# Aggregation phase reworked: two 512-row chunks per pipeline step, four-slot row and one-hot buffers, paired bucket registers, reordered Scalar and Vector work

A Trainium2 kernel in raw Bass, reviewed for correctness before it was run.

## The reference

~~~python
import numpy as np
import jax
import jax.numpy as jnp
def _softmax(x, axis=-1):
    return jax.nn.softmax(x, axis=axis)
def _gelu(x):
    return jax.nn.gelu(x, approximate=True)
def _silu(x):
    return jax.nn.silu(x)
def _sigmoid(x):
    return jax.nn.sigmoid(x)
def _layernorm(x, axis=-1, eps=1e-05):
    m = jnp.mean(x, axis=axis, keepdims=True)
    v = jnp.var(x, axis=axis, keepdims=True)
    return (x - m) / jnp.sqrt(v + eps)
def _scatter_add(tgt, idx, src, axis=0):
    return tgt.at[idx].add(src)
def _segment_sum(src, seg, n):
    return jax.ops.segment_sum(src, seg, n)
kernel_name = 'mk_gnn_preln_d1_gnn_r8_563013'
def setup_inputs(seed: int=0):
    np.random.seed(seed)
    _w = jnp.asarray
    def _rec_inputs():
        import jax
        import jax.numpy as jnp
        _gk = jax.random.key(seed)
        x = -0.000202 + 1 * jax.random.normal(jax.random.fold_in(_gk, 1), (12500, 128), jnp.float32)
        _s = jax.random.randint(jax.random.fold_in(_gk, 2), (200000,), 0, 12500, jnp.int32)
        _d = jax.random.randint(jax.random.fold_in(_gk, 3), (200000,), 0, 12500, jnp.int32)
        _loop = jnp.arange(12500, dtype=jnp.int32)
        src = jnp.concatenate([_s, _d, _loop])
        dst = jnp.concatenate([_d, _s, _loop])
        _o = jnp.argsort(dst, stable=True)
        src = src[_o]
        dst = dst[_o]
        edge_attr_64 = 0.000189758 + 1.00013 * jax.random.normal(jax.random.fold_in(_gk, 11), (412500, 64), jnp.float32)
        return (x, src, dst, edge_attr_64)
    x, src, dst, edge_attr_64 = _rec_inputs()
    def _L0_gnn_setup():
        import jax, jax.numpy as jnp
        import numpy as np
        N_NODES = 6250
        N_EDGES = 100000
        F_NODE = 128
        F_EDGE = 64
        MSG = 32
        key = jax.random.key(seed)
        k1, k2, k3, k4, k5, k6, k7 = jax.random.split(key, 7)
        node_features = jax.random.normal(k1, (N_NODES, F_NODE), dtype=jnp.float32)
        edge_node_indices = jax.random.randint(k2, (2, N_EDGES), 0, N_NODES, dtype=jnp.int64)
        edge_features = jax.random.normal(k3, (N_EDGES, F_EDGE), dtype=jnp.float32)
        edge_in = 2 * F_NODE + F_EDGE
        node_in = F_NODE + MSG
        W_edge = jax.random.uniform(k4, (edge_in, MSG), dtype=jnp.float32, minval=-1.0, maxval=1.0) / np.sqrt(edge_in)
        b_edge = jax.random.uniform(k5, (MSG,), dtype=jnp.float32, minval=-1.0, maxval=1.0) / np.sqrt(edge_in)
        W_node = jax.random.uniform(k6, (node_in, F_NODE), dtype=jnp.float32, minval=-1.0, maxval=1.0) / np.sqrt(node_in)
        b_node = jax.random.uniform(k7, (F_NODE,), dtype=jnp.float32, minval=-1.0, maxval=1.0) / np.sqrt(node_in)
        return {'node_features': node_features, 'edge_node_indices': edge_node_indices, 'edge_features': edge_features, 'W_edge': W_edge, 'b_edge': b_edge, 'W_node': W_node, 'b_node': b_node}
    _L0_gnn_all = _L0_gnn_setup()
    _L0_gnn_in = {k: v for k, v in _L0_gnn_all.items() if k in ('W_edge', 'b_edge', 'W_node', 'b_node')}
    del _L0_gnn_all
    return {'x': x, 'src': src, 'dst': dst, 'edge_attr_64': edge_attr_64, 'L0_gnn_W_edge': _L0_gnn_in['W_edge'], 'L0_gnn_b_edge': _L0_gnn_in['b_edge'], 'L0_gnn_W_node': _L0_gnn_in['W_node'], 'L0_gnn_b_node': _L0_gnn_in['b_node']}
def reference(x, src, dst, edge_attr_64, L0_gnn_W_edge, L0_gnn_b_edge, L0_gnn_W_node, L0_gnn_b_node):
    import jax
    import jax.numpy as jnp
    def _L0_gnn_ref(node_features, edge_node_indices, edge_features, W_edge, b_edge, W_node, b_node):
        import jax, jax.numpy as jnp
        import numpy as np
        N_NODES = 6250
        N_EDGES = 100000
        F_NODE = 128
        F_EDGE = 64
        MSG = 32
        node0 = edge_node_indices[0]
        node1 = edge_node_indices[1]
        message_input = jnp.concatenate([node_features[node0], node_features[node1], edge_features], axis=1)
        messages = jax.nn.relu(message_input @ W_edge + b_edge)
        msg_sums = jax.ops.segment_sum(messages, node0, num_segments=node_features.shape[0])
        node_input = jnp.concatenate([node_features, msg_sums], axis=1)
        return jax.nn.relu(node_input @ W_node + b_node)
    edge_index = jnp.stack([src, dst])
    h = jnp.maximum(_layernorm(x, axis=-1), 0.0)
    x = x + _L0_gnn_ref(h, edge_index, edge_attr_64, L0_gnn_W_edge, L0_gnn_b_edge, L0_gnn_W_node, L0_gnn_b_node)
    return x
_drawn_inputs = setup_inputs
def setup_inputs(seed=0):
    import zlib
    import numpy as np
    out = dict(_drawn_inputs(seed))
    spreads = {}
    factors = {'L0_gnn_b_node': 2.749}
    for name, (base, spread) in spreads.items():
        noise = np.random.default_rng([zlib.crc32(name.encode()), seed]).standard_normal(out[name].shape)
        drawn = base * np.exp(spread * noise) if base else spread * noise
        out[name] = jnp.asarray(drawn.astype(out[name].dtype))
    for name, factor in factors.items():
        out[name] = (out[name] * factor).astype(out[name].dtype)
    return out
~~~

## The kernel before

This version passed the check below.

Parts that the change does not touch are left out, as marked.

~~~python
import concourse.bass as bass
from concourse import mybir
from contextlib import ExitStack
def gnn_layer(nc, x, src, dst, ef, w_edge, b_edge, w_node, b_node, y):
    f32, bf16, i32 = mybir.dt.float32, mybir.dt.bfloat16, mybir.dt.int32
    ALU = mybir.AluOpType
    ACT = mybir.ActivationFunctionType
    AX = mybir.AxisListType.X
    ds = bass.ds
    P = 128
    N, F = x.shape
    E, FE = ef.shape
    M = w_edge.shape[1]
    J = 4
    T = P * J
    NS = -(-E // T)
    LAST0 = E - T
    SEEN = (NS * T - E) // J
    assert (NS * T - E) % J == 0 and NS % 2 == 0
    SB = -(-NS // P)
    NB = -(-N // P)
    NTAIL = N - (NB - 1) * P
    NS2 = -(-(E // T + NB + 1) // 8) * 8
    assert NS2 * T >= E + NB * (T - 1)
    ROWS = NS2 * T
    RW = M + 1
    SPARE = NB
    CB = 14
    NC = NB // CB
    assert NC * CB == NB
    WC = F + 2 * M
    FG = 4
    NG = -(-NB // FG)
    rows = nc.dram_tensor("edge_rows", (ROWS, RW), f32, kind="Internal").ap()
    b_parts = nc.dram_tensor("b_parts", ((NB + 1) * P, 3 * M), bf16, kind="Internal").ap()
    b_rows = nc.dram_tensor("b_rows", (NB * P, M), f32, kind="Internal").ap()
    bucket_dram = nc.dram_tensor("bucket_of", (1, P * 8), i32, kind="Internal").ap()
    ctx = ExitStack()
    with ctx:
        def sb(name, shape, dt, where=ctx):
            return where.enter_context(nc.sbuf_tensor(name, shape, dt))
        def sem(name):
            return ctx.enter_context(nc.semaphore(name))
        psum = ctx.enter_context(nc.psum_tensor("psum", [P, 8, 512], f32))
# ... lines 45 to 82 left out
        with ExitStack() as tmp:
# ... lines 84 to 98 left out
            REST = NS - 1 - (SB - 1) * P
            block = tmp.enter_context(nc.Block())
            @block.sync
            def _(sp):
# ... lines 103 to 111 left out
                sp.wait_ge(bucket_out, 16)
                sp.dma_start(bucket_row[:, :], bucket_dram).then_inc(bucket_in, 16)
                sp.wait_ge(bucket_in, 16)
            @block.gpsimd
            def _(pool):
# ... lines 117 to 126 left out
                pool.memset(identf[:, :], 0.0).then_inc(consts, 1)
                pool.iota(iota_i[:, :], pattern=[[1, P]], base=0, channel_multiplier=0).then_inc(consts, 1)
                pool.iota(part_i[:, :], pattern=[[0, 1]], base=0, channel_multiplier=1).then_inc(consts, 1)
                pool.iota(sidx_i[:, :], pattern=[[1, 8]], base=0, channel_multiplier=8).then_inc(consts, 1)
                pool.wait_ge(consts, 9)
                for m in (ident, identf):
# ... lines 133 to 137 left out
            def _(dve):
                n = [0]
                def link(ins, signal=None):
                    if signal is not None:
                        ins.then_inc(signal, 1)
                        dve.wait_ge(signal, 1)
                        return
                    n[0] += 1
# ... lines 146 to 148 left out
                dve.wait_ge(consts, 12)
                v.tensor_copy(iota[:, :], iota_i[:, :]).then_inc(cast, 1)
                v.tensor_copy(iotaf[:, :], iota_i[:, :]).then_inc(cast, 1)
                v.tensor_copy(partf[:, :], part_i[:, :]).then_inc(cast, 1)
# ... lines 153 to 170 left out
                for b in range(SB):
                    dve.wait_ge(cols_t, b + 1)
                    v.tensor_copy(dst_col[:, b * P:(b + 1) * P, :],
                                  psum[:, 4 + b % 2, :].rearrange("p (j s) -> p s j", j=J)).then_inc(dcols_out, 1)
                dve.wait_ge(flag_mm, 1)
                link(v.tensor_scalar(viol[:, :], psum[:, 6, 0:1], 1.0, None, ALU.min))
# ... lines 177 to 182 left out
                with dve.Fori(0, NB) as h:
                    v.tensor_scalar(junk, flat, iotaf[:, ds(h, 1)], 0.0, ALU.is_equal, ALU.add,
                                    accum_out=part_counts[:, ds(h, 1)]).then_inc(counted, 1)
                    dve.wait_ge(counted, h + 1)
                dve.wait_ge(count_mm, 1)
# ... lines 188 to 200 left out
            def _(pe):
                pe.wait_ge(consts, 12)
                pe.wait_ge(idx_rows, 1)
                for b in range(SB):
# ... lines 205 to 207 left out
                    for bank, row, idn in ((0, hi_row, ident), (2, lo_row, ident), (4, t1[:, :, :].bitcast(f32), identf)):
                        for j in range(J):
                            out = psum[:, 4 + b % 2, j * P:(j + 1) * P] if bank == 4 else psumb[:, bank + b % 2, j * P:(j + 1) * P]
                            last = nc.tensor.transpose(out, row[:, b, :].rearrange("s (p j) -> s j p", j=J)[:, j, :], idn[:, :])
                    last.then_inc(cols_t, 1)
                pe.wait_ge(viol_ready, 1)
                nc.tensor.matmul(psum[:, 6, 0:1], ones[:, :], violb[:, :], start=True, stop=True).then_inc(flag_mm, 1)
                pe.wait_ge(counted, NB)
                nc.tensor.matmul(psum[:, 7, 0:NB], onesf[:, :], part_counts[:, :], start=True, stop=True).then_inc(count_mm, 1)
            @block.scalar
            def _(act):
# ... lines 219 to 224 left out
                for q in range(FG):
                    act.dma_start(w_sum[q * M:(q + 1) * M, q, :], w_node[F:F + M, :]).then_inc(weights_in, 16)
                act.dma_start(bias[:, 0:F], b_node.unsqueeze(0).broadcast_to([P, F])).then_inc(weights_in, 16)
                act.dma_start(bias[:, F + M:WC], b_edge.unsqueeze(0).broadcast_to([P, M])).then_inc(weights_in, 16)
                act.wait_ge(consts, 1)
                reps = ROWS * RW // (P * 1243)
                act.dma_start(rows.rearrange("r c -> (r c)").rearrange("(p a c) -> p a c", p=P, c=1243),
                              filler[:, :].unsqueeze(1).broadcast_to([P, reps, 1243])).then_inc(filled, 16)
                for b in range(SB):
                    act.wait_ge(cols_t, b + 1)
                    for bank, col in ((0, hi_col), (2, lo_col)):
                        nc.scalar.copy(col[:, b * P:(b + 1) * P, :],
                                       psumb[:, bank + b % 2, 0:T].rearrange("p (j s) -> p s j", j=J)).then_inc(cols_out, 1)
        x_in = [sem("x_in0"), sem("x_in1")]
        row_sum, mean, centred, sq_done = sem("row_sum"), sem("mean"), sem("centred"), sem("sq_done")
# ... lines 240 to 244 left out
        with ExitStack() as tmp:
# ... lines 246 to 257 left out
            def _(sp):
                def load(c, k, whole):
                    r0 = c * (CB * P)
                    sp.dma_start(xb[:, k, 0:CB - 1, :],
                                 x[ds(r0, (CB - 1) * P), :].rearrange("(b p) f -> p b f", p=P)).then_inc(x_in[k], 16)
                    n = P if whole else NTAIL
                    sp.dma_start(xb[0:n, k, CB - 1, :], x[ds(r0 + (CB - 1) * P, n), :]).then_inc(x_in[k], 16)
                def store(c):
                    sp.wait_ge(tabs_done, 4 * (c + 1))
# ... lines 267 to 279 left out
            def _(pool):
                pool.memset(a_tab[:, NB, :, :], 0.0).then_inc(spare_clear, 1)
                pool.memset(bst[:, 0, :, :], 0.0).then_inc(spare_clear, 1)
                pool.wait_ge(spare_clear, 2)
# ... lines 284 to 286 left out
            def _(dve):
                v = nc.vector
                dve.wait_ge(spare_out, 16)
                with dve.Fori(0, NC) as c:
                    xs = xb[:, ds(c % 2, 1), :, :].rearrange("p o b f -> p (o b) f")
                    def done(ins, signal):
                        ins.then_inc(signal, 1)
                        dve.wait_ge(signal, c + 1)
                    def bc(i):
                        return stat[:, i, :].unsqueeze(2).broadcast_to([P, CB, F])
# ... lines 297 to 319 left out
                    for t in range(3):
                        v.tensor_copy(bst[:, :, t, :], abp[:, t, :, M:2 * M])
                        last = v.tensor_copy(a_tab[:, ds(c * CB, CB), t, :], abp[:, t, :, 0:M])
                    last.then_inc(tabs_done, 4)
                    dve.wait_ge(tabs_done, 4 * (c + 1))
            @block.tensor
            def _(pe):
                pe.wait_ge(weights_in, 16 * (5 + FG + 2))
                with pe.Fori(0, NC) as c:
                    pe.wait_ge(h_ready, c + 1)
                    def transpose(b):
                        if b >= 2:
                            pe.wait_ge(ht_out, c * CB + (b - 1))
                        nc.tensor.transpose(psum[:, b % 2, 0:P], hn[:, b, :], identf[:, :]).then_inc(ht_t, 1)
                    transpose(0)
                    for b in range(CB):
# ... lines 336 to 344 left out
            def _(act):
                a = nc.scalar
                with act.Fori(0, NC) as c:
# ... lines 348 to 351 left out
                    for b in range(CB):
                        act.wait_ge(ht_t, c * CB + (b + 1))
                        if b >= 2:
                            act.wait_ge(node_mm, c * CB + (b - 1))
                        a.activation(ht[:, b % 2, :], psum[:, b % 2, 0:P], ACT.Relu).then_inc(ht_out, 1)
                    act.wait_ge(node_out, (c + 1) * CB)
                    a.copy(abp[:, 0, :, :], ab[:, :, :]).then_inc(part_h, 1)
                    act.wait_ge(part_r, c + 1)
                    a.copy(abp[:, 1, :, :], rest[:, :, :]).then_inc(part_m, 1)
        ef_in = [sem("ef_in0"), sem("ef_in1")]
        bw_in = [sem("bw_in0"), sem("bw_in1")]
# ... lines 363 to 369 left out
        with ExitStack() as tmp:
# ... lines 371 to 382 left out
            block = tmp.enter_context(nc.Block())
            def in_pairs(eng, step):
                for k in range(2):
                    step(0, k)
# ... lines 387 to 398 left out
            def _(sp):
                def step(i, k):
# ... lines 401 to 404 left out
                    sp.dma_start(eft_in[:, k, :, :].rearrange("p j f -> p (j f)"),
                                 ef[ds(e0, T), :].rearrange("(p j) f -> p (j f)", j=J)).then_inc(ef_in[k], 16)
                    first = sp.value_load(dst[ds(e0, 1)].rearrange("(a b) -> a b", a=1), min_val=0, max_val=N - 1)
                    if later:
                        sp.wait_ge(pre, t - 1)
                    sp.dma_start(bwin[:, k, :, :].rearrange("p t m -> p (t m)"), b_parts[ds(first, P), :]).then_inc(bw_in[k], 16)
                in_pairs(sp, step)
            @block.gpsimd
            def _(pool):
# ... lines 414 to 416 left out
                def step(i, k, general):
                    t = 2 * i + k
                    later = not (isinstance(i, int) and i == 0)
                    if general:
                        if later:
                            pool.wait_ge(rec_ready, t - 1)
                        pool.tensor_copy(gidx[:, k, :], dst_col[:, ds(t, 1), :].rearrange("p o j -> p (o j)")).then_inc(gidx_ready, 1)
                        pool.wait_ge(gidx_ready, t + 1)
                        pool.sem_inc(pool_turns, 1)
# ... lines 426 to 435 left out
                    for j in range(J):
                        pool.indirect_dma_start(out=rows[:, :], out_offset=bass.IndirectOffsetOnAxis(ap=pos[:, k, j:j + 1], axis=0),
                                                in_=rec[:, k, j, :], in_offset=None,
                                                bounds_check=ROWS - 1, oob_is_err=False).then_inc(scattered[k], 16)
                flag = pool.value_load(general_i[0:1, 0:1], min_val=0, max_val=1)
                with pool.If(flag != 0):
# ... lines 442 to 448 left out
            def _(pe):
                te = nc.tensor
                def spread(i, k):
# ... lines 452 to 458 left out
                    for q in range(2):
                        last = te.transpose(psum[:, k, q * P:(q + 1) * P],
                                            eft_in[:, k, 2 * q:2 * q + 2, :].rearrange("p j f -> p (j f)"), identf[:, :])
                    last.then_inc(ef_t, 1)
                    if later:
                        pe.wait_ge(window, t - 1)
                    te.matmul(psum[:, 2 + k, :], ident[:, ds(t % P, 1)].broadcast_to([P, P]),
                              rel_row[:, ds(t // P, 1), :].rearrange("s o e -> s (o e)"), start=True, stop=True).then_inc(rel_bc, 1)
                def step(i, k):
                    t = 2 * i + k
# ... lines 469 to 473 left out
                    if later:
                        pe.wait_ge(ranks_read, t - 1)
                    te.matmul(cum[:, 0:J * NB], upper[:, :], h, start=True, stop=False)
                    te.matmul(cum[:, J * NB:(J + 1) * NB], ones[:, :], h[:, (J - 1) * NB:], start=False, stop=False)
                    te.matmul(cum[:, NB:J * NB], ones[:, :], h[:, 0:(J - 1) * NB], start=False, stop=False)
                    for d in range(2, J + 1):
                        last = te.matmul(cum[:, d * NB:(J + 1) * NB], ones[:, :], h[:, 0:(J + 1 - d) * NB], start=False, stop=d == J)
                    last.then_inc(ranks, 1)
                    out = psum[:, 6 + k, 0:J * M]
                    pe.wait_ge(ef_out, t + 1)
                    if later:
                        pe.wait_ge(rec_ready, t - 1)
                    for q in range(2):
                        te.matmul(out[:, q * 2 * M:(q + 1) * 2 * M], eft[:, k, q * P:(q + 1) * P], w_ef[:, :], start=q == 0, stop=False)
                    pe.wait_ge(window, t + 1)
                    pe.wait_ge(bw_in[k], 16 * (i + 1))
                    for j in range(J):
                        for part in range(3):
                            last = te.matmul(out[:, j * M:(j + 1) * M], win[:, k, j * P:(j + 1) * P], bwin[:, k, part, :],
                                             start=False, stop=j == J - 1 and part == 2)
                    last.then_inc(pre, 1)
                spread(0, 0)
                in_pairs(pe, step)
            @block.scalar
            def _(act):
                def step(i, k):
                    t = 2 * i + k
                    later = not (isinstance(i, int) and i == 0)
                    act.wait_ge(ef_t, t + 1)
                    if later:
                        act.wait_ge(pre, t - 1)
                    nc.scalar.copy(eft[:, k, :], psum[:, k, 0:2 * P]).then_inc(ef_out, 1)
                    if later:
                        act.wait_ge(scattered[k], 16 * J * i)
                    nc.scalar.copy(rec[:, k, :, M:RW], lo_col[:, ds(t, 1), :].rearrange("p o j -> p j o")).then_inc(lo_ready, 1)
                in_pairs(act, step)
            @block.vector
            def _(dve):
                v = nc.vector
                def onehots(i, k):
                    if not exists(i, k):
                        return
                    t = 2 * i + k
                    later = not (isinstance(i, int) and i == 0)
                    dve.wait_ge(rel_bc, t + 1)
                    if later:
                        dve.wait_ge(pre, t - 1)
                    v.tensor_scalar(win[:, k, :], psum[:, 2 + k, :], match[:, 0:1], None, ALU.is_equal).then_inc(window, 1)
                    if later:
                        dve.wait_ge(ranks, t - 1)
                        dve.wait_ge(pos_ready, t - 1)
                    v.tensor_tensor(out=hot[:, k, :, :], in0=iota[:, 0:NB].unsqueeze(1).broadcast_to([P, J, NB]),
                                    in1=hi_col[:, ds(t, 1), :].rearrange("p o j -> p j o").broadcast_to([P, J, NB]),
                                    op=ALU.is_equal).then_inc(onehot, 1)
                def step(i, k):
                    t = 2 * i + k
                    later = not (isinstance(i, int) and i == 0)
                    onehots(*after(i, k))
                    cum = psum[:, 4 + k, :]
                    dve.wait_ge(ranks, t + 1)
                    if later or k:
                        dve.wait_ge(ranks_read, t)
                    v.tensor_tensor(out=s1[:, :, :], in0=cum[:, 0:J * NB].rearrange("p (j b) -> p j b", j=J),
                                    in1=base[:, :].unsqueeze(1).broadcast_to([P, J, NB]), op=ALU.add).then_inc(dve_p, 1)
                    dve.wait_ge(dve_p, 3 * t + 1)
                    v.tensor_tensor(out=base[:, :], in0=base[:, :], in1=cum[:, J * NB:(J + 1) * NB], op=ALU.add).then_inc(ranks_read, 1)
                    v.tensor_tensor(out=s2[:, :, :], in0=s1[:, :, :], in1=hot[:, k, :, :], op=ALU.mult).then_inc(dve_p, 1)
                    dve.wait_ge(pre, t + 1)
                    dve.wait_ge(gathered, t + 1)
                    if later:
                        dve.wait_ge(scattered[k], 16 * J * i)
                    v.tensor_tensor(out=rec[:, k, :, 0:M], in0=psum[:, 6 + k, 0:J * M].rearrange("p (j m) -> p j m", j=J),
                                    in1=gat[:, k, :, :], op=ALU.add).then_inc(rec_ready, 1)
                    dve.wait_ge(dve_p, 3 * t + 2)
                    v.tensor_reduce(out=pos_f[:, :], in_=s2[:, :, :], op=ALU.add, axis=AX).then_inc(dve_p, 1)
                    dve.wait_ge(dve_p, 3 * t + 3)
                    tail = isinstance(i, int) and t == NS - 1
                    ins = v.tensor_copy(pos[:, k, :], pos_f[:, :])
                    if tail:
                        ins.then_inc(tail_pos, 1)
                        dve.wait_ge(tail_pos, 1)
                        ins = v.memset(pos[0:SEEN, k, :], ROWS)
                    ins.then_inc(pos_ready, 1)
                onehots(0, 0)
                in_pairs(dve, step)
        acc = sb("acc", [P, FG * NG, M], f32)
        assert FG * NG > NB
        GS = 4
        NGR = NS2 // GS
        rows_in = [sem("rows_in0"), sem("rows_in1")]
        acc_clear = sem("acc_clear")
        lo_hot, lo_hot_t, lo_hot_out = sem("lo_hot"), sem("lo_hot_t"), sem("lo_hot_out")
        a_mm, summed, msg_h, msg_r, msg_m, msg_l = sem("a_mm"), sem("summed"), sem("msg_h"), sem("msg_r"), sem("msg_m"), sem("msg_l")
        sum_mm, sum_added = sem("sum_mm"), sem("sum_added")
        with ExitStack() as tmp:
            rec2 = sb("rec2", [P, 2, GS, J, RW], f32, tmp)
            lhot = sb("lhot", [P, GS, J, P], bf16, tmp)
            lhot_t = sb("lhot_t", [P, 2, J, P], bf16, tmp)
            msg = sb("msg", [P, 2, J, M], f32, tmp)
            msgr = sb("msgr", [P, 2, J, M], f32, tmp)
            msgp = sb("msgp", [P, 2, 3, J, M], bf16, tmp)
            block = tmp.enter_context(nc.Block())
            def shift(g, k, n):
                return g + (k + n) // GS, (k + n) % GS
            def inside(g, k):
                return not isinstance(g, int) or 0 <= GS * g + k < NS2
            def from_(g, k, n):
                return not isinstance(g, int) or GS * g + k >= n
            def in_groups(eng, step):
                for g in (-1, 0):
                    for k in range(GS):
                        step(g, k)
                with eng.Fori(1, NGR - 1) as g:
                    for k in range(GS):
                        step(g, k)
                for g in (NGR - 1, NGR):
                    for k in range(GS):
                        step(g, k)
            @block.sync
            def _(sp):
                def load(g, q, later):
                    if later:
                        sp.wait_ge(summed, GS * (g - 1))
                    sp.dma_start(rec2[:, q, :, :, :].rearrange("p s j w -> p s (j w)"),
                                 rows[ds(g * (GS * T), GS * T), :].rearrange("(s p j) w -> p s (j w)", s=GS, j=J))\
                        .then_inc(rows_in[q], 16)
                for q in range(2):
                    load(q, q, False)
                with sp.Fori(1, NGR // 2) as i:
                    for q in range(2):
                        load(2 * i + q, q, True)
            @block.gpsimd
            def _(pool):
                pool.memset(acc[:, :, :], 0.0).then_inc(acc_clear, 1)
            @block.tensor
            def _(pe):
                te = nc.tensor
                def turn(g, k):
                    if not inside(g, k):
                        return
                    s = GS * g + k
                    pe.wait_ge(lo_hot, s + 1)
                    if from_(g, k, 2):
                        pe.wait_ge(lo_hot_out, s - 1)
                    for j in range(J):
                        last = te.transpose(psumb[:, k % 2, j * P:(j + 1) * P], lhot[:, k, j, :], ident[:, :])
                    last.then_inc(lo_hot_t, 1)
                def add_a(g, k):
                    if not inside(g, k):
                        return
                    s = GS * g + k
                    bucket = pe.value_load(bucket_row[0:1, ds(s, 1)], min_val=0, max_val=SPARE)
                    pe.wait_ge(lo_hot_out, s + 1)
                    if from_(g, k, 2):
                        pe.wait_ge(summed, s - 1)
                    for j in range(J):
                        for part in range(3):
                            last = te.matmul(psum[:, 2 + k % 2, j * M:(j + 1) * M], lhot_t[:, k % 2, j, :],
                                             a_tab[:, ds(bucket, 1), part, :].rearrange("p o m -> p (o m)"),
                                             start=j == 0 and part == 0, stop=j == J - 1 and part == 2)
                    last.then_inc(a_mm, 1)
                def sum_up(g, k):
                    if not inside(g, k):
                        return
                    s = GS * g + k
                    pe.wait_ge(msg_l, s + 1)
                    if from_(g, k, 2):
                        pe.wait_ge(sum_added, s - 1)
                    for j in range(J):
                        for part in range(3):
                            last = te.matmul(psum[:, 4 + k % 2, 0:M], lhot[:, k, j, :], msgp[:, k % 2, part, j, :],
                                             start=j == 0 and part == 0, stop=j == J - 1 and part == 2)
                    last.then_inc(sum_mm, 1)
                def step(g, k):
                    turn(*shift(g, k, 1))
                    add_a(g, k)
                    sum_up(*shift(g, k, -1))
                in_groups(pe, step)
            @block.scalar
            def _(act):
                def step(g, k):
                    if inside(*shift(g, k, -1)):
                        s, q = GS * g + k - 1, (k - 1) % 2
                        act.wait_ge(msg_r, s + 1)
                        nc.scalar.copy(msgp[:, q, 1, :, :], msgr[:, q, :, :]).then_inc(msg_m, 1)
                    if inside(*shift(g, k, 1)):
                        gg, kk = shift(g, k, 1)
                        s, q = GS * g + k + 1, (k + 1) % 2
                        act.wait_ge(lo_hot_t, s + 1)
                        if from_(gg, kk, 2):
                            act.wait_ge(a_mm, s - 1)
                        nc.scalar.copy(lhot_t[:, q, :, :].rearrange("p j e -> p (j e)"), psumb[:, q, 0:T]).then_inc(lo_hot_out, 1)
                    if inside(g, k):
                        s, q = GS * g + k, k % 2
                        act.wait_ge(summed, s + 1)
                        if from_(g, k, 2):
                            act.wait_ge(sum_mm, s - 1)
                        nc.scalar.activation(msgp[:, q, 0, :, :], msg[:, q, :, :], ACT.Relu).then_inc(msg_h, 1)
                in_groups(act, step)
            @block.vector
            def _(dve):
                v = nc.vector
                dve.wait_ge(acc_clear, 1)
                def rows_of(g, k):
                    return rec2[:, ds(g % 2, 1), k, :, :].rearrange("p o j w -> p (o j) w")
                def one_hot(g, k):
                    if not inside(g, k):
                        return
                    s = GS * g + k
                    if k == 0:
                        arrived(g)
                    if from_(g, k, GS):
                        dve.wait_ge(sum_mm, s - GS + 1)
                    v.tensor_tensor(out=lhot[:, k, :, :], in0=iota[:, :].unsqueeze(1).broadcast_to([P, J, P]),
                                    in1=rows_of(g, k)[:, :, M:RW].broadcast_to([P, J, P]), op=ALU.is_equal).then_inc(lo_hot, 1)
                def arrived(g):
                    if isinstance(g, int):
                        dve.wait_ge(rows_in[g % 2], 16 * (g // 2 + 1))
                    else:
                        dve.wait_ge(rows_in[0], 16 * ((g + 2) // 2))
                        dve.wait_ge(rows_in[1], 16 * ((g + 1) // 2))
                def step(g, k):
                    before = shift(g, k, -1)
                    if inside(*before):
                        s, q = GS * g + k - 1, (k - 1) % 2
                        dve.wait_ge(msg_h, s + 1)
                        v.scalar_tensor_tensor(out=msgr[:, q, :, :].rearrange("p j m -> p (j m)"),
                                               in0=msg[:, q, :, :].rearrange("p j m -> p (j m)"), scalar=0.0,
                                               in1=msgp[:, q, 0, :, :].rearrange("p j m -> p (j m)"),
                                               op0=ALU.max, op1=ALU.subtract).then_inc(msg_r, 1)
                    one_hot(*shift(g, k, 2))
                    if inside(g, k):
                        s, q = GS * g + k, k % 2
                        dve.wait_ge(a_mm, s + 1)
                        if from_(g, k, 2):
                            dve.wait_ge(msg_r, s - 1)
                        v.tensor_tensor(out=msg[:, q, :, :], in0=psum[:, 2 + q, 0:J * M].rearrange("p (j m) -> p j m", j=J),
                                        in1=rows_of(g, k)[:, :, 0:M], op=ALU.add).then_inc(summed, 1)
                    if inside(*before):
                        s, q = GS * g + k - 1, (k - 1) % 2
                        dve.wait_ge(msg_m, s + 1)
                        v.tensor_tensor(out=msgp[:, q, 2, :, :], in0=msgr[:, q, :, :], in1=msgp[:, q, 1, :, :],
                                        op=ALU.subtract).then_inc(msg_l, 1)
                    if inside(*shift(g, k, -2)):
                        s, q = GS * g + k - 2, k % 2
                        bucket = dve.value_load(bucket_row[0:1, ds(s, 1)], min_val=0, max_val=SPARE)
                        dve.wait_ge(sum_mm, s + 1)
                        if from_(g, k, 3):
                            dve.wait_ge(sum_added, s)
                        a = acc[:, ds(bucket, 1), :].rearrange("p o m -> p (o m)")
                        v.tensor_tensor(out=a, in0=a, in1=psum[:, 4 + q, 0:M], op=ALU.add).then_inc(sum_added, 1)
                in_groups(dve, step)
        x_again, sums_t, sums_out, y_mm = sem("x_again"), sem("sums_t"), sem("sums_out"), sem("y_mm")
        z_ready, y_ready, y_out, x_free = sem("z_ready"), sem("y_ready"), sem("y_out"), sem("x_free")
        with ExitStack() as tmp:
            xf = sb("xf", [P, NG, FG, F], f32, tmp)
            st = sb("st", [P, 2, P], f32, tmp)
            z = sb("z", [P, 2, FG * F], f32, tmp)
            LB = NB - (NG - 1) * FG
            x_clear = sem("x_clear")
            cp = sb("cp", [P, 2, P], f32, tmp)
            sums_cp = sem("sums_cp")
            assert NG % 2 == 1
            def finish(eng, step):
                for k in range(2):
                    step(k, k, FG)
                with eng.Fori(1, NG // 2) as i:
                    for k in range(2):
                        step(2 * i + k, k, FG)
                step(NG - 1, 0, LB)
            block = tmp.enter_context(nc.Block())
            @block.sync
            def _(sp):
                main = (NB - 1) * P
                xb_ = xf[:, :, :, :].rearrange("p g q f -> p (g q) f")
                sp.dma_start(xb_[:, 0:NB - 1, :], x[0:main, :].rearrange("(b p) f -> p b f", p=P)).then_inc(x_again, 16)
                sp.wait_ge(x_clear, 1)
                sp.dma_start(xb_[0:NTAIL, NB - 1, :], x[main:N, :]).then_inc(x_again, 16)
                with sp.Fori(0, NG - 1) as g:
                    sp.wait_ge(y_ready, g + 1)
                    sp.dma_start(y[ds(g * (FG * P), FG * P), :].rearrange("(q p) f -> p q f", p=P),
                                 xf[:, ds(g, 1), :, :].rearrange("p o q f -> p (o q) f")).then_inc(y_out, 16)
                sp.wait_ge(y_ready, NG)
                r0 = (NG - 1) * FG * P
                sp.dma_start(y[r0:main, :].rearrange("(q p) f -> p q f", p=P), xf[:, NG - 1, 0:LB - 1, :]).then_inc(y_out, 16)
                sp.dma_start(y[main:N, :], xf[0:NTAIL, NG - 1, LB - 1, :]).then_inc(y_out, 16)
                sp.wait_ge(y_out, 16 * (NG + 1))
            @block.gpsimd
            def _(pool):
                pool.memset(xf[:, NG - 1, LB - 1, :], 0.0).then_inc(x_clear, 1)
            @block.tensor
            def _(pe):
                def step(g, k, nb):
                    later = not (isinstance(g, int) and g < 2)
                    pe.wait_ge(sums_cp, g + 1)
                    if later:
                        pe.wait_ge(sums_out, g - 1)
                    nc.tensor.transpose(psum[:, k, 0:P], cp[:, k, :], identf[:, :]).then_inc(sums_t, 1)
                    pe.wait_ge(sums_out, g + 1)
                    if later:
                        pe.wait_ge(z_ready, g - 1)
                    nc.tensor.matmul(psum[:, 2 + k, 0:nb * F], st[:, k, :],
                                     w_sum[:, 0:nb, :].rearrange("p q f -> p (q f)"), start=True, stop=True).then_inc(y_mm, 1)
                finish(pe, step)
            @block.scalar
            def _(act):
                def copy(g, k):
                    later = not (isinstance(g, int) and g < 2)
                    if later:
                        act.wait_ge(sums_t, g - 1)
                    nc.scalar.copy(cp[:, k, :], acc[:, ds(g * FG, FG), :].rearrange("p q m -> p (q m)")).then_inc(sums_cp, 1)
                def step(g, k, nb):
                    later = not (isinstance(g, int) and g < 2)
                    copy(g, k)
                    act.wait_ge(sums_t, g + 1)
                    if later:
                        act.wait_ge(y_mm, g - 1)
                    nc.scalar.copy(st[:, k, :], psum[:, k, 0:P]).then_inc(sums_out, 1)
                finish(act, step)
            @block.vector
            def _(dve):
                v = nc.vector
                dve.wait_ge(x_again, 32)
                def step(g, k, nb):
                    later = not (isinstance(g, int) and g < 2)
                    dve.wait_ge(y_mm, g + 1)
                    if later:
                        dve.wait_ge(y_ready, g - 1)
                    v.tensor_tensor(out=z[:, k, 0:nb * F], in0=psum[:, 2 + k, 0:nb * F],
                                    in1=ypart[:, ds(g * FG, nb), :].rearrange("p q f -> p (q f)"), op=ALU.add).then_inc(z_ready, 1)
                    dve.wait_ge(z_ready, g + 1)
                    xg = xf[:, ds(g, 1), 0:nb, :].rearrange("p o q f -> p (o q f)")
                    v.scalar_tensor_tensor(out=xg, in0=z[:, k, 0:nb * F], scalar=0.0, in1=xg, op0=ALU.max, op1=ALU.add)\
                        .then_inc(y_ready, 1)
                finish(dve, step)
def kernel(x, src, dst, edge_attr_64, L0_gnn_W_edge, L0_gnn_b_edge, L0_gnn_W_node, L0_gnn_b_node):
    import numpy as np
    import concourse.bacc as bacc
    from concourse import mybir as mb
    from concourse.bass_utils import run_bass_kernel_spmd
    ins = {"x": x, "src": src, "dst": dst, "edge_attr": edge_attr_64, "w_edge": L0_gnn_W_edge,
# ... lines 815 to 817 left out
    for name, a in ins.items():
        a = np.ascontiguousarray(a)
        arrays[name] = a
        aps.append(nc.dram_tensor(name, a.shape, mb.dt.from_np(a.dtype), kind="ExternalInput").ap())
    out = nc.dram_tensor("y", tuple(x.shape), mb.dt.float32, kind="ExternalOutput").ap()
# ... lines 823 to 826 left out
~~~

## The change

The phase that turns bucketed edge rows into messages and sums them per node now handles two chunks of 512 rows per step instead of one, so most Vector, Scalar and semaphore operations cover twice the data. Row loads fill half of a four-step buffer at a time. Both bucket numbers of a step come from one register load, and the two accumulator additions are separated by other Vector work so that the wait between them is hidden. The Scalar engine copies the next transposed one-hot before it finishes the message split.

~~~diff
--- before.py
+++ after.py
@@ -557,173 +557,180 @@
                 onehots(0, 0)
                 in_pairs(dve, step)
         acc = sb("acc", [P, FG * NG, M], f32)
         assert FG * NG > NB
-        GS = 4
-        NGR = NS2 // GS
+        U = 2
+        J2 = U * J
+        BODY = 4
+        STEPS = NS2 // U
+        assert STEPS % BODY == 0
         rows_in = [sem("rows_in0"), sem("rows_in1")]
         acc_clear = sem("acc_clear")
         lo_hot, lo_hot_t, lo_hot_out = sem("lo_hot"), sem("lo_hot_t"), sem("lo_hot_out")
-        a_mm, summed, msg_h, msg_r, msg_m, msg_l = sem("a_mm"), sem("summed"), sem("msg_h"), sem("msg_r"), sem("msg_m"), sem("msg_l")
-        sum_mm, sum_added = sem("sum_mm"), sem("sum_added")
+        a_mm, msg_sum, msg_h, msg_r = sem("a_mm"), sem("msg_sum"), sem("msg_h"), sem("msg_r")
+        msg_m, msg_l, sum_mm, acc_first, acc_second = sem("msg_m"), sem("msg_l"), sem("sum_mm"), sem("acc_first"), sem("acc_second")
         with ExitStack() as tmp:
-            rec2 = sb("rec2", [P, 2, GS, J, RW], f32, tmp)
-            lhot = sb("lhot", [P, GS, J, P], bf16, tmp)
-            lhot_t = sb("lhot_t", [P, 2, J, P], bf16, tmp)
-            msg = sb("msg", [P, 2, J, M], f32, tmp)
-            msgr = sb("msgr", [P, 2, J, M], f32, tmp)
-            msgp = sb("msgp", [P, 2, 3, J, M], bf16, tmp)
+            rec2 = sb("rec2", [P, BODY, U, J, RW], f32, tmp)
+            lhot = sb("lhot", [P, BODY, J2, P], bf16, tmp)
+            lhot_t = sb("lhot_t", [P, 2, J2, P], bf16, tmp)
+            msg = sb("msg", [P, 2, J2, M], f32, tmp)
+            msgr = sb("msgr", [P, 2, J2, M], f32, tmp)
+            msgp = sb("msgp", [P, 2, 3, J2, M], bf16, tmp)
             block = tmp.enter_context(nc.Block())
             def shift(g, k, n):
-                return g + (k + n) // GS, (k + n) % GS
+                return g + (k + n) // BODY, (k + n) % BODY
             def inside(g, k):
-                return not isinstance(g, int) or 0 <= GS * g + k < NS2
+                return not isinstance(g, int) or 0 <= BODY * g + k < STEPS
             def from_(g, k, n):
-                return not isinstance(g, int) or GS * g + k >= n
-            def in_groups(eng, step):
+                return not isinstance(g, int) or BODY * g + k >= n
+            def in_bodies(eng, step):
+                last = STEPS // BODY - 1
                 for g in (-1, 0):
-                    for k in range(GS):
+                    for k in range(BODY):
                         step(g, k)
-                with eng.Fori(1, NGR - 1) as g:
-                    for k in range(GS):
+                with eng.Fori(1, last) as g:
+                    for k in range(BODY):
                         step(g, k)
-                for g in (NGR - 1, NGR):
-                    for k in range(GS):
+                for g in (last, last + 1):
+                    for k in range(BODY):
                         step(g, k)
             @block.sync
             def _(sp):
                 def load(g, q, later):
                     if later:
-                        sp.wait_ge(summed, GS * (g - 1))
-                    sp.dma_start(rec2[:, q, :, :, :].rearrange("p s j w -> p s (j w)"),
-                                 rows[ds(g * (GS * T), GS * T), :].rearrange("(s p j) w -> p s (j w)", s=GS, j=J))\
+                        sp.wait_ge(msg_sum, BODY * (g - 1) + 2 * q + 2)
+                    sp.dma_start(rec2[:, 2 * q:2 * q + 2, :, :, :].rearrange("p a u j w -> p (a u) (j w)"),
+                                 rows[ds((g * 2 + q) * (2 * U * T), 2 * U * T), :].rearrange("(s p j) w -> p s (j w)", p=P, j=J))\
                         .then_inc(rows_in[q], 16)
                 for q in range(2):
-                    load(q, q, False)
-                with sp.Fori(1, NGR // 2) as i:
+                    load(0, q, False)
+                with sp.Fori(1, STEPS // BODY) as g:
                     for q in range(2):
-                        load(2 * i + q, q, True)
+                        load(g, q, True)
             @block.gpsimd
             def _(pool):
                 pool.memset(acc[:, :, :], 0.0).then_inc(acc_clear, 1)
             @block.tensor
             def _(pe):
                 te = nc.tensor
+                bucket = [pe.alloc_register(f"pe_bucket{u}") for u in range(U)]
                 def turn(g, k):
                     if not inside(g, k):
                         return
-                    s = GS * g + k
+                    s = BODY * g + k
                     pe.wait_ge(lo_hot, s + 1)
                     if from_(g, k, 2):
                         pe.wait_ge(lo_hot_out, s - 1)
-                    for j in range(J):
+                    for j in range(J2):
                         last = te.transpose(psumb[:, k % 2, j * P:(j + 1) * P], lhot[:, k, j, :], ident[:, :])
                     last.then_inc(lo_hot_t, 1)
-                def add_a(g, k):
-                    if not inside(g, k):
-                        return
-                    s = GS * g + k
-                    bucket = pe.value_load(bucket_row[0:1, ds(s, 1)], min_val=0, max_val=SPARE)
+                def add_a(g, k, bs):
+                    s = BODY * g + k
                     pe.wait_ge(lo_hot_out, s + 1)
                     if from_(g, k, 2):
-                        pe.wait_ge(summed, s - 1)
-                    for j in range(J):
+                        pe.wait_ge(msg_sum, s - 1)
+                    for j in range(J2):
                         for part in range(3):
                             last = te.matmul(psum[:, 2 + k % 2, j * M:(j + 1) * M], lhot_t[:, k % 2, j, :],
-                                             a_tab[:, ds(bucket, 1), part, :].rearrange("p o m -> p (o m)"),
-                                             start=j == 0 and part == 0, stop=j == J - 1 and part == 2)
+                                             a_tab[:, ds(bs[j // J], 1), part, :].rearrange("p o m -> p (o m)"),
+                                             start=j == 0 and part == 0, stop=j == J2 - 1 and part == 2)
                     last.then_inc(a_mm, 1)
                 def sum_up(g, k):
                     if not inside(g, k):
                         return
-                    s = GS * g + k
+                    s = BODY * g + k
                     pe.wait_ge(msg_l, s + 1)
                     if from_(g, k, 2):
-                        pe.wait_ge(sum_added, s - 1)
-                    for j in range(J):
+                        pe.wait_ge(acc_second, s - 1)
+                    for j in range(J2):
+                        u = j // J
                         for part in range(3):
-                            last = te.matmul(psum[:, 4 + k % 2, 0:M], lhot[:, k, j, :], msgp[:, k % 2, part, j, :],
-                                             start=j == 0 and part == 0, stop=j == J - 1 and part == 2)
+                            last = te.matmul(psum[:, 4 + k % 2, u * M:(u + 1) * M], lhot[:, k, j, :], msgp[:, k % 2, part, j, :],
+                                             start=j == 0 and part == 0, stop=j == J2 - 1 and part == 2)
                     last.then_inc(sum_mm, 1)
                 def step(g, k):
+                    if inside(g, k):
+                        pe.load(bucket, bucket_row[0:1, ds((BODY * g + k) * U, U)])
+                        bs = [pe.snap(b, min_val=0, max_val=SPARE) for b in bucket]
                     turn(*shift(g, k, 1))
-                    add_a(g, k)
+                    if inside(g, k):
+                        add_a(g, k, bs)
                     sum_up(*shift(g, k, -1))
-                in_groups(pe, step)
+                in_bodies(pe, step)
             @block.scalar
             def _(act):
                 def step(g, k):
+                    if inside(*shift(g, k, 1)):
+                        s, q = BODY * g + k + 1, (k + 1) % 2
+                        act.wait_ge(lo_hot_t, s + 1)
+                        if from_(*shift(g, k, 1), 2):
+                            act.wait_ge(a_mm, s - 1)
+                        nc.scalar.copy(lhot_t[:, q, :, :].rearrange("p j e -> p (j e)"), psumb[:, q, 0:J2 * P]).then_inc(lo_hot_out, 1)
                     if inside(*shift(g, k, -1)):
-                        s, q = GS * g + k - 1, (k - 1) % 2
+                        s, q = BODY * g + k - 1, (k - 1) % 2
                         act.wait_ge(msg_r, s + 1)
                         nc.scalar.copy(msgp[:, q, 1, :, :], msgr[:, q, :, :]).then_inc(msg_m, 1)
-                    if inside(*shift(g, k, 1)):
-                        gg, kk = shift(g, k, 1)
-                        s, q = GS * g + k + 1, (k + 1) % 2
-                        act.wait_ge(lo_hot_t, s + 1)
-                        if from_(gg, kk, 2):
-                            act.wait_ge(a_mm, s - 1)
-                        nc.scalar.copy(lhot_t[:, q, :, :].rearrange("p j e -> p (j e)"), psumb[:, q, 0:T]).then_inc(lo_hot_out, 1)
                     if inside(g, k):
-                        s, q = GS * g + k, k % 2
-                        act.wait_ge(summed, s + 1)
+                        s, q = BODY * g + k, k % 2
+                        act.wait_ge(msg_sum, s + 1)
                         if from_(g, k, 2):
                             act.wait_ge(sum_mm, s - 1)
                         nc.scalar.activation(msgp[:, q, 0, :, :], msg[:, q, :, :], ACT.Relu).then_inc(msg_h, 1)
-                in_groups(act, step)
+                in_bodies(act, step)
             @block.vector
             def _(dve):
                 v = nc.vector
+                bucket = [dve.alloc_register(f"dve_bucket{u}") for u in range(U)]
                 dve.wait_ge(acc_clear, 1)
-                def rows_of(g, k):
-                    return rec2[:, ds(g % 2, 1), k, :, :].rearrange("p o j w -> p (o j) w")
                 def one_hot(g, k):
                     if not inside(g, k):
                         return
-                    s = GS * g + k
-                    if k == 0:
-                        arrived(g)
-                    if from_(g, k, GS):
-                        dve.wait_ge(sum_mm, s - GS + 1)
-                    v.tensor_tensor(out=lhot[:, k, :, :], in0=iota[:, :].unsqueeze(1).broadcast_to([P, J, P]),
-                                    in1=rows_of(g, k)[:, :, M:RW].broadcast_to([P, J, P]), op=ALU.is_equal).then_inc(lo_hot, 1)
-                def arrived(g):
-                    if isinstance(g, int):
-                        dve.wait_ge(rows_in[g % 2], 16 * (g // 2 + 1))
-                    else:
-                        dve.wait_ge(rows_in[0], 16 * ((g + 2) // 2))
-                        dve.wait_ge(rows_in[1], 16 * ((g + 1) // 2))
+                    s = BODY * g + k
+                    if k % 2 == 0:
+                        dve.wait_ge(rows_in[k // 2], 16 * (g + 1))
+                    if from_(g, k, BODY):
+                        dve.wait_ge(sum_mm, s - BODY + 1)
+                    v.tensor_tensor(out=lhot[:, k, :, :], in0=iota[:, :].unsqueeze(1).broadcast_to([P, J2, P]),
+                                    in1=rec2[:, k, :, :, M:RW].rearrange("p u j o -> p (u j) o").broadcast_to([P, J2, P]),
+                                    op=ALU.is_equal).then_inc(lo_hot, 1)
+                def add_sum(k, bs, u, signal):
+                    a = acc[:, ds(bs[u], 1), :].rearrange("p o m -> p (o m)")
+                    v.tensor_tensor(out=a, in0=a, in1=psum[:, 4 + k % 2, u * M:(u + 1) * M], op=ALU.add).then_inc(signal, 1)
                 def step(g, k):
-                    before = shift(g, k, -1)
-                    if inside(*before):
-                        s, q = GS * g + k - 1, (k - 1) % 2
-                        dve.wait_ge(msg_h, s + 1)
+                    two_before, before = inside(*shift(g, k, -2)), inside(*shift(g, k, -1))
+                    s = BODY * g + k
+                    if two_before:
+                        dve.load(bucket, bucket_row[0:1, ds((s - 2) * U, U)])
+                        bs = [dve.snap(b, min_val=0, max_val=SPARE) for b in bucket]
+                    if before:
+                        q = (k - 1) % 2
+                        dve.wait_ge(msg_h, s)
                         v.scalar_tensor_tensor(out=msgr[:, q, :, :].rearrange("p j m -> p (j m)"),
                                                in0=msg[:, q, :, :].rearrange("p j m -> p (j m)"), scalar=0.0,
                                                in1=msgp[:, q, 0, :, :].rearrange("p j m -> p (j m)"),
                                                op0=ALU.max, op1=ALU.subtract).then_inc(msg_r, 1)
+                    if two_before:
+                        dve.wait_ge(sum_mm, s - 1)
+                        if from_(g, k, 3):
+                            dve.wait_ge(acc_second, s - 2)
+                        add_sum(k, bs, 0, acc_first)
                     one_hot(*shift(g, k, 2))
+                    if two_before:
+                        dve.wait_ge(acc_first, s - 1)
+                        add_sum(k, bs, 1, acc_second)
                     if inside(g, k):
-                        s, q = GS * g + k, k % 2
+                        q = k % 2
                         dve.wait_ge(a_mm, s + 1)
                         if from_(g, k, 2):
                             dve.wait_ge(msg_r, s - 1)
-                        v.tensor_tensor(out=msg[:, q, :, :], in0=psum[:, 2 + q, 0:J * M].rearrange("p (j m) -> p j m", j=J),
-                                        in1=rows_of(g, k)[:, :, 0:M], op=ALU.add).then_inc(summed, 1)
-                    if inside(*before):
-                        s, q = GS * g + k - 1, (k - 1) % 2
-                        dve.wait_ge(msg_m, s + 1)
+                        v.tensor_tensor(out=msg[:, q, :, :], in0=psum[:, 2 + q, 0:J2 * M].rearrange("p (j m) -> p j m", j=J2),
+                                        in1=rec2[:, k, :, :, 0:M].rearrange("p u j m -> p (u j) m"), op=ALU.add).then_inc(msg_sum, 1)
+                    if before:
+                        q = (k - 1) % 2
+                        dve.wait_ge(msg_m, s)
                         v.tensor_tensor(out=msgp[:, q, 2, :, :], in0=msgr[:, q, :, :], in1=msgp[:, q, 1, :, :],
                                         op=ALU.subtract).then_inc(msg_l, 1)
-                    if inside(*shift(g, k, -2)):
-                        s, q = GS * g + k - 2, k % 2
-                        bucket = dve.value_load(bucket_row[0:1, ds(s, 1)], min_val=0, max_val=SPARE)
-                        dve.wait_ge(sum_mm, s + 1)
-                        if from_(g, k, 3):
-                            dve.wait_ge(sum_added, s)
-                        a = acc[:, ds(bucket, 1), :].rearrange("p o m -> p (o m)")
-                        v.tensor_tensor(out=a, in0=a, in1=psum[:, 4 + q, 0:M], op=ALU.add).then_inc(sum_added, 1)
-                in_groups(dve, step)
+                in_bodies(dve, step)
         x_again, sums_t, sums_out, y_mm = sem("x_again"), sem("sums_t"), sem("sums_out"), sem("y_mm")
         z_ready, y_ready, y_out, x_free = sem("z_ready"), sem("y_ready"), sem("y_out"), sem("x_free")
         with ExitStack() as tmp:
             xf = sb("xf", [P, NG, FG, F], f32, tmp)
~~~

## The check

The check is the build for the chip, then a run in the instruction-level simulator with its race detector on. The run must end, and the outputs must be finite and agree with the reference within bounds. The ways it can end:

A. it passes
B. a data race: two accesses to the same memory (SBUF, PSUM or DRAM) that nothing orders, a PSUM bank conflict among them
C. a semaphore race: a wait that different increments can meet, or an increment or clear that is not ordered with a wait and can change what the wait sees
D. deadlock or hang: instructions wait on each other for ever, whether the build finds the cycle, the simulator stops, or the run times out
E. NaN or inf turns up in an output or on the way
F. wrong values: finite, but they differ from the reference by more than the check allows
G. a read of memory that was never written or still holds another tile's data, or an access out of bounds
H. the build refuses the kernel: no space, an operand or instruction that the hardware rules do not allow, or a check of the builder such as low-precision accumulation
I. the chip stops the program with an error

## The review, before the run

**Sizes.** E = 412500 and NB = 98 give NS2 = 904, so STEPS = 452 and there are 113 bodies; the assert on `BODY` holds. The loop bodies run g = -1, 0, then 1..111, then 112, 113. `inside` cuts the ends, and the largest shifted step in the loop is 4·111+3+2 = 449. `bucket_row` was filled from 1024 entries and 904 are read.

**Row layout.** `rows[ds((g * 2 + q) * (2 * U * T), 2 * U * T), :]` starts at chunk 4(2g+q). Slot a, half u is chunk 2(4g+2q+a)+u, which is the index used in `bucket_row[0:1, ds((BODY * g + k) * U, U)]`. The `(u j)` merge is legal because the u stride is 4·33, exactly J times the j stride.

**rec2 reuse.** Load (g,q) waits for `msg_sum` ≥ 4(g-1)+2q+2, so both old steps in that half are summed. Their one-hot reads are ordered through `lo_hot`, `lo_hot_t`, `lo_hot_out` and `a_mm` before `msg_sum`. One DMA at most is in flight per `rows_in[q]`, and `16 * (g + 1)` matches it. One-hot 4g+2q runs in Vector step 4g+2q-2, while the load needs step 4g+2q-3. That leaves little prefetch, but no cycle.

**PSUM.**
- Banks 0/1: eight bf16 transposes take 1024 elements, exactly 2 KiB. `turn` waits for `lo_hot_out` of step s-2. This assumes `psumb` views the full bank as bf16; its definition is not shown.
- Banks 2/3: 8·32 = 256 fp32 fit, and `msg_sum` of s-2 guards the rewrite.
- Banks 4/5: two 32-column sums share a bank. Only the first matmul has `start`; it clears the bits of the whole bank, so the second region's first matmul overwrites. The Trainium skill's PSUM page describes this idiom, and `add_a` already used it. Reuse waits for `acc_second` ≥ s-1, which follows `acc_first`.

**Accumulator.** The two halves may name the same bucket. `dve.wait_ge(acc_first, s - 1)` orders the second add after the first. `dve.wait_ge(acc_second, s - 2)` orders the next step's first add. Both counts are exact, and the first real add (s = 2) needs only `acc_clear`.

**Other buffers.**
- `lhot`: slot reuse waits for `sum_mm` of s-4.
- `lhot_t`: reuse waits for `a_mm` of s-2.
- `msg`: reuse waits for `msg_r` of s-2, which follows that step's Relu through `msg_h`.
- `msgr` and all three `msgp` parts: each is reached through the Relu's wait for `sum_mm` of s-2, then `msg_h`, `msg_r`, `msg_m`.

**Deadlock.** Per step s:
- PE does turn(s+1), add_a(s), sum_up(s-1).
- Scalar does copy_t(s+1), copy_m(s-1), relu(s).
- Vector does residual(s-1), add0(s-2), one_hot(s+2), add1(s-2), msg_sum(s), low part(s-1).

Given earlier steps, turn(s+1) needs only one_hot from Vector step s-1, and copy_t(s+1) needs that turn. The Vector engine's early wait on `sum_mm` needs sum_up(s-2), which depends on the low part from Vector step s-1. The PE then reaches add_a(s), the Vector engine msg_sum(s), and sum_up(s-1) follows the low part. Moving copy_t first adds no cycle. Each semaphore has one incrementing source.

**Space and numerics.** Temporaries grow to about 23 KB per partition. The following phase already allocates `xf` at 51 KB in the same place. The bf16 splits and per-chunk addition order are unchanged. The row prefill and indices are unchanged, so no new unwritten read appears.

**Registers.** The least trusted place is `pe.load(bucket, bucket_row[...])` with a list of two registers, followed by `pe.snap(b, min_val=0, max_val=SPARE)`. A fresh snap per step avoids stale values when the next load rewrites the registers. Risk remains if the builder refuses the two-element form or runs short of registers, since each PE step now has six dynamic table addresses instead of three. Earlier code reached this through `value_load`, so the pieces probably exist.

Chances: A 82%, B 4%, C 2%, D 3%, E 1%, F 2%, G 1%, H 5%, I 0%.

Forecast: A

## The result

The version passed the check.

## Why

The pass shows that the build took the code, the run ended, the race detector stayed quiet and the values agreed. The reasons below come from reading the code. No run with a part left out is shown, so every slip named here was not run.

**Row buffer.** The count in `sp.wait_ge(msg_sum, BODY * (g - 1) + 2 * q + 2)` is exact on both sides. Load (g, q) overwrites slots 2q and 2q+1, last used by steps 4g+2q-4 and 4g+2q-3. The count is met when both of those sums are done.
- With one less, the load could overwrite rows that the sum of step 4g+2q-3 still reads, a race.
- With one more, the load would need the sum of step 4g+2q-2. In that Vector step `one_hot(*shift(g, k, 2))` stands before that sum and waits for this same load, so neither could move.

The one-hot's own reads are covered too. Its result passes through `lo_hot`, `lo_hot_t`, `lo_hot_out` and `a_mm` before `msg_sum` can rise. Each `rows_in[q]` has at most one load in flight, so `16 * (g + 1)` can be met only by the load meant.

**Two adds into `acc`.** A bucket has roughly 4200 edges on average, more than eight 512-row chunks, so the two halves of a step often name the same bucket. `dve.wait_ge(acc_first, s - 1)` makes the second add wait for the first. `dve.wait_ge(acc_second, s - 2)` makes the next step's first add wait for the previous second. The one-hot placed between the adds does not touch `acc`. Program order alone is no guarantee: the Trainium skill's page "VectorE: DVE Perf Modes" reports, for the cases it measured, stale reads when an instruction reads what the one directly before it wrote with no semaphore between them. It also reports that one instruction in between removed them, but in the last steps no one-hot stands between the two adds.

**Shared sum bank.** Both halves lie in bank `4 + k % 2`, in columns 0–31 and 32–63. Only the first matmul of a step's sum has `start`. It clears the written bits of the bank, so the second half's first matmul overwrites instead of adding to old sums. `pe.wait_ge(acc_second, s - 1)` holds the next use until both halves have been read. Here that order also follows from `pe.wait_ge(msg_l, s + 1)`: the Vector step that writes this low part has first passed `dve.wait_ge(acc_second, s - 2)` with its own s one higher, which is the same count. Taken alone, a wait on `acc_first` would not cover the read of the second half.

**Moved waits.** The adds now come early in the Vector step and wait for `sum_mm` of step s-2. That sum needs the low part of step s-2, written at the end of Vector step s-1, so the work lies behind. Had the adds taken step s-1, their wait would depend on the low part of s-1, which stands later in the same Vector step: a deadlock.

**Registers.** Both engines load two bucket numbers and take fresh values with `snap` in every step. The pass shows that the builder accepts this form. It fits the row layout: slot a of half q, part u, is chunk 2(4g+2q+a)+u, the index used in `bucket_row`.

The run does not settle whether each wait is needed, nor whether the version is faster.

## On a chip

The pass covers one set of inputs under the simulator's timing, so it leaves open how the register-addressed reads of `a_tab` and adds into `acc` behave on a chip and how much of each row load is exposed. The shared-bank accumulation rests on the Trainium skill's page "PSUM — Partial Sum Buffer", which gives the bank-wide clearing of written bits as measured on trn2. Nothing shown is a chip run of this kernel.

## The review in hindsight

The forecast of A was right. What decided it was the ordered list of work per engine and step under "Deadlock", together with the exact counts for the accumulator. Listing the new order showed that the early wait on `sum_mm` reaches back only to the low part written in the previous Vector step, so the reordering closes no cycle. The two accumulator lines were checked for the case that matters, both halves naming one bucket.

The row buffer was also judged rightly. "That leaves little prefetch, but no cycle" is true, but understates it: the threshold has no room at all. One more in the wait would have been a deadlock, because the one-hot that needs the load precedes the next `msg_sum` in the same Vector step. Saying so would have marked this as a delicate number in the change.

The place it trusted least, the two-register `load` with `snap`, was a reasonable choice, since the printed earlier code used only `value_load`. The build accepted it.

## What to carry to other kernels

When a change splits a buffer into slots and moves work within an engine's step, test each reuse wait one lower and one higher: lower should expose a read still to come unless another wait already implies the order, and higher may close a cycle with a wait earlier in the same step. When one step makes two updates to an address held in a register, assume the addresses are equal and look for a semaphore between the updates, because program order on the Vector engine is no guarantee. When two accumulation regions share a PSUM bank and quadrant under a single starting matmul, check that they take disjoint columns, that the starting matmul comes first and writes every 32-partition quadrant the others write, and that reuse is ordered after the last reader of the bank.
